# A change to a kernel

A Trainium2 kernel in raw Bass. Each change is traced through the code before it is run; then its result is given, and at the end why.

## The inputs

From the reference program:

~~~python
kernel_name = 'mk_vit_tower_d1_tok_img256_r4_ccaee5'
~~~

The reference program's inputs, by name, type and shape:

~~~text
x: float32 [4, 64, 56, 56]
L0_tok_w1: float32 [192, 64]
L0_tok_b1: float32 [192]
L0_tok_w2: float32 [64, 64]
L0_tok_b2: float32 [64]
L0_tok_pos_emb: float32 [7, 7]
L0_attn_Wq: float32 [64, 64]
L0_attn_Wk: float32 [64, 64]
L0_attn_Wv: float32 [64, 64]
L0_ffn_Wr: float32 [64, 8]
L0_ffn_br: float32 [8]
L0_ffn_W1: float32 [8, 64, 128]
L0_ffn_b1: float32 [8, 128]
L0_ffn_W2: float32 [8, 128, 64]
L0_ffn_b2: float32 [8, 64]
L0_ffn_gamma: float32 [64]
L0_ffn_beta: float32 [64]
~~~

## The kernel

This version passes the check below. Parts that the changes do not touch are left out, as marked.

~~~python
import math
import numpy as np
import concourse.bass as bass
from concourse import mybir
from contextlib import ExitStack
F32 = mybir.dt.float32
F16 = mybir.dt.float16
BF16 = mybir.dt.bfloat16
I32 = mybir.dt.int32
LOW = F16
ALU = mybir.AluOpType
ACT = mybir.ActivationFunctionType
AX = mybir.AxisListType
B, C, HT = 4, 64, 56
WS, NH = 4, 8
WT = WS * WS
NTOK = HT * HT
NW = HT // WS
NPAIR = NW * NW // 2
TILES = -(-NTOK // 128)
UT = 5
UPB = TILES // UT
UNITS = B * UPB
UP = UT * 4
UC = UP * WT
UTOK = UT * 128
HF = UTOK // 2
NE, NF = 8, 128
EPS = 1e-5
RW = HT + 2
RAWW = 6 + HT * RW + 2
KC = 512
NKC = 3
UPRIGHT = 12
REST = NTOK - 128 * UPRIGHT - KC * NKC
CAPACITY = float(math.ceil(B * NTOK * 1.25 / NE))
HEAD_ROWS = 20
C_ID, C_REP, C_HEAD, C_EDGE = 0, 128, 256, 264
C_RANK = C_EDGE + TILES * WT
C_DIAG = C_RANK + NE
C_END = C_DIAG + B
def constants():
    p = np.arange(128)
    c = np.zeros((128, C_END), np.float32)
    c[:, C_ID:C_ID + 128] = np.eye(128)
    m = np.arange(32)
    for j in range(4):
        c[:, C_REP + 32 * j:C_REP + 32 * j + 32] = (p[:, None] // 64 == m[None] // WT) & (p[:, None] % 64 // WT == j) & (p[:, None] % WT == m[None] % WT)
    c[:, C_HEAD:C_HEAD + NH] = p[:, None] % NH == np.arange(NH)[None]
    half = WS // 2
    edge = np.zeros((128, TILES, WT), np.float32)
    for t in range(TILES):
        for q in range(128):
            pair = 4 * t + q // 32
            if pair >= NPAIR:
                continue
            wi, wj = pair // (NW // 2), 2 * (pair % (NW // 2)) + q % 32 // 16
            qi, qj = q % WT // WS, q % WS
            for k in range(WT):
                ki, kj = k // WS, k % WS
                if (wi == NW - 1 and (qi >= half) != (ki >= half)) or (wj == NW - 1 and (qj >= half) != (kj >= half)):
                    edge[q, t, k] = -1e30
    c[:, C_EDGE:C_EDGE + TILES * WT] = edge.reshape(128, -1)
    c[:, C_RANK:C_RANK + NE] = NE - np.arange(NE)[None]
    c[:, C_DIAG:C_DIAG + B] = p[:, None] == np.arange(B)[None]
    return c
W_Q, W_K, W_V, W_O, W_BV, W_B2, W_POS, W_BQ, W_BK = 0, 128, 256, 384, 512, 576, 640, 656, 657
W_END = 658
def vit_tower(nc, x, wts, Wq, Wk, Wv, Wr, br, W1, b1_t, W2, fb2, gamma, beta, cst, out, tok):
    ctx = ExitStack()
    with ctx:
        def sb(name, shape, dt=F32):
            return ctx.enter_context(nc.sbuf_tensor(name, shape, dt))
        def sem(name):
            return ctx.enter_context(nc.semaphore(name))
        two = ctx.enter_context(nc.psum_tensor("banks34", [128, 1024], F32))
        bank = [two[:, 512 * (i - 3):512 * (i - 3) + 512] if i in (3, 4) else ctx.enter_context(nc.psum_tensor(f"bank{i}", [128, 512], F32)) for i in range(8)]
# ... lines 78 to 82 left out
        cs = sb("cs", [128, C_END])
        id16 = sb("id16", [128, 128], F16)
        bias = sb("bias", [128, TILES, WT])
# ... lines 86 to 94 left out
        ident = cs[:, C_ID:C_ID + 128]
        scr = sb("scr", [128, 22300])
        at = [0]
        def cut(n, dt=F32):
            words = n if dt in (F32, I32) else -(-n // 2)
            a = scr[:, at[0]:at[0] + words]
            at[0] += words
            assert at[0] <= 22300, at[0]
            return a if dt == F32 else a.bitcast(dt)
# ... lines 104 to 120 left out
        GROUP = 5
        NP = 2 * GROUP
        GROUPS = TILES // GROUP
        p32 = [cut(UTOK) for _ in range(NP)]
# ... lines 125 to 132 left out
        xt3 = [cut(384) for _ in range(2)]
        hs = [[cut(UTOK) for _ in range(2)] for _ in range(2)]
        y1 = cut(UT * C)
        yo = [cut(UT * C).rearrange("p (t c) -> p t c", c=C) for _ in range(2)]
        y2 = [cut(UT * C) for _ in range(2)]
        w2f = ln_q[:, 0:C]
        wd = cut(NE * (NF + 2 * C)).rearrange("p (e c) -> p e c", e=NE)
        w1d, w2d = wd[:, :, 0:NF], wd[:, :, NF:NF + 2 * C]
        b1d = cut(NE)
        pick = [cut(128) for _ in range(NE)]
        pick1 = [p32[e // 5][:, 128 * (e % 5):128 * (e % 5) + 128] for e in range(NE)]
        gelu1 = cut(1)
        gate = cut(2 * B)
        acc3t = cut(B)
        rt = cut(160)
        cf = cut(2 * B * NE * 2)
        ln_s3 = [ln_s, cut(6 * UT)]
        ln_c3 = [ln_c[:, :], cut(UT * C)]
        w1s = cut(B * 2 * NF).rearrange("p (n f) -> p n f", f=NF)
        w2s = cut(B * 2 * C).rearrange("p (n c) -> p n c", c=C)
        b1s = cut(B * 2)
        b2s = cut(B * C).rearrange("p (b c) -> p b c", c=C)
        wq2, wk2, wv2 = (sb(n, [64, 128]) for n in ("wq2", "wk2", "wv2"))
        an = sb("an", [128, 128])
# ... lines 157 to 162 left out
        ones = sb("ones", [128, 128])
        S = {n: sem(n) for n in (
            "consts_loaded",
            "win_weights_loaded",
            "glob_weights_loaded",
            "expert_weights_loaded",
            "band_ordered",
            "vector_chain",
            "scalar_chain",
# ... lines 172 to 218 left out
            "router_step_tensor",
            "logits_shifted",
            "router_exp_ready",
            "diagonal_ready",
            "diagonal_ready_vector",
            "expert_added",
            "gelu_loaded",
            "first_weights_ready",
            "second_weights_ready",
            "hidden_sums_ready",
            "hidden_ready",
# ... lines 230 to 241 left out
            def __init__(self, eng, name):
                self.eng, self.sem, self.n = eng, S[name], 0
            def __call__(self, ins, lag=0, meanwhile=None):
                self.n += 1
                ins.then_inc(self.sem, 1)
                if meanwhile:
                    meanwhile()
                if self.n > lag:
                    self.eng.wait_ge(self.sem, self.n - lag)
        def halves(ap):
            return ap.rearrange("p (n q) -> p n q", q=WT)
        def bc(ap, shape):
            return ap.to_broadcast(shape)
        def tk(ap, c=C):
            return ap.rearrange("p (t c) -> p t c", c=c)
        def unit_tiles(u):
            return slice(u * UT, u * UT + UT)
        PAIRS = UT * NKC
# ... lines 260 to 293 left out
        WRITES = {"E": 2, "M": 2, "L": 1, "Q": 1, "T": 1, "F": 1, "V": 0}
        WRITE_NS = {"E": 272, "M": 108, "L": 160, "Q": 410, "T": 350, "F": 550}
        READ_NS = {"E": 425, "M": 607, "L": 420, "Q": 900, "T": 450, "F": 1400}
# ... lines 297 to 318 left out
        STAGES = 6
        def unit_of(it, stage):
            u = it - stage
            return u if 0 <= u < UNITS else None
        def bands_needed(u):
            b, s_ = u // UPB, u % UPB
            return NW * b + min(NW, -(-UP * (s_ + 1) // (NW // 2)))
        def band_rows(u):
            s_ = u % UPB
            return list(range(8 * UT * s_ // NW, min(NW, 8 * UT * (s_ + 1) // NW)))
        def band(b, a_):
            return (out[b].rearrange("(a i b j) c -> a b i (j c)", a=NW, i=WS, b=NW)[a_],
                    tok[b].rearrange("(n i j) c -> n i (j c)", i=WS, j=WS)[a_ * NW:(a_ + 1) * NW])
        def out_bank(kind, i, n, part=0):
            return bank[bank_of[kind, i, n, part]]
        SIDES = ((0, 2), (1, 3, 4))
        SIDE_AT = (0, 256)
        def hidden_at(i):
            side = next(z for z in range(2) if i in SIDES[z])
            return SIDE_AT[side] + 128 * SIDES[side].index(i)
        def chosen(n):
            return bank[7 if n == 1 else 1]
        @block.sync
        def _(sp):
            def load_x(b):
                head = HEAD_ROWS if b == 0 else 0
                image = []
                for hf in range(2):
                    off = 4 * (1 - hf)
                    image.append(raw[b % 2][64 * hf:64 * hf + 64, off:off + HT * RW].rearrange("p (r c) -> p r c", c=RW))
                    if head:
                        sp.dma_start(image[hf][:, 0:head, 0:HT], x[b, :, 2:2 + head, :]).then_inc(S["image_head_loaded"], 16)
                for hf, im in enumerate(image):
                    sp.dma_start(im[:, head:HT - 2, 0:HT], x[b, :, 2 + head:HT, :]).then_inc(S[f"image_loaded{b % 2}"], 16)
                    sp.dma_start(im[:, HT - 2:HT, 0:HT], x[b, :, 0:2, :]).then_inc(S[f"image_loaded{b % 2}"], 16)
            sp.dma_start(wt[:, :], wts).then_inc(S["win_weights_loaded"], 16)
            load_x(0)
            load_x(1)
            for d, s in ((wq2, Wq), (wk2, Wk), (wv2, Wv)):
                for hf in range(2):
                    sp.dma_start(d[:, 64 * hf:64 * hf + 64], s).then_inc(S["glob_weights_loaded"], 16)
            sp.dma_start(wr[:, :], Wr).then_inc(S["glob_weights_loaded"], 16)
            sp.dma_start(brr[:, :], br.to_broadcast([B, NE])).then_inc(S["glob_weights_loaded"], 16)
            sp.dma_start(gar[:, :], gamma.to_broadcast([128, C])).then_inc(S["glob_weights_loaded"], 16)
            sp.dma_start(ber[:, :], beta.to_broadcast([128, C])).then_inc(S["glob_weights_loaded"], 16)
            for b in range(2, B):
                sp.wait_ge(S["band_ordered"], NW * (b - 1))
                load_x(b)
            sp.wait_ge(S["window_phase_done"], 1)
            for hf in range(2):
                sp.dma_start(w1d[64 * hf:64 * hf + 64], W1.rearrange("e d f -> d e f")).then_inc(S["expert_weights_loaded"], 16)
            sp.dma_start(w2d[:, :, 0:C], W2.rearrange("e f d -> f e d")).then_inc(S["expert_weights_loaded"], 16)
            sp.dma_start(b1d, b1_t).then_inc(S["expert_weights_loaded"], 16)
            sp.dma_start(w2d[:, :, C:2 * C], fb2.rearrange("(o e) d -> o e d", o=1).to_broadcast([128, NE, C])).then_inc(S["expert_weights_loaded"], 16)
            def bands(u):
                sp.wait_ge(S[f"tokens_out{u % 2}"], 16 * (u // 2 + 1))
                for a_ in band_rows(u)[0::2 if u == UNITS - 1 else 1]:
                    dst, src = band(u // UPB, a_)
                    sp.dma_start(dst, src).then_inc(S["out_stored"], 16)
            for u in range(UNITS):
                sp.wait_ge(S["out_ready"], u + 1)
                dst = tok[u // UPB].rearrange("(t p) c -> p t c", p=128)[:, u % UPB * UT:u % UPB * UT + UT, :]
                sp.dma_start(dst, yo[u % 2]).then_inc(S[f"tokens_out{u % 2}"], 16)
                if u >= 1:
                    bands(u - 1)
            bands(UNITS - 1)
            sp.wait_ge(S["out_stored"], 16 * B * NW)
# ... lines 386 to 388 left out
        def _(g):
# ... lines 390 to 415 left out
            def s_shift(u):
                g.wait_ge(S["scores_max_ready"], 2 * u + 2)
                s = s1.rearrange("p (n k) -> p n k", k=WT)
                g.tensor_tensor(s, s, bc(mx.rearrange("p (n o) -> p n o", o=1), [128, UT * NH, WT]), ALU.subtract).then_inc(S["scores_shifted"], 1)
                g.wait_ge(S["scores_shifted"], u + 1)
            def p_norm(u):
                g.wait_ge(S["win_exp_ready"], 2 * u + 2)
                g.tensor_tensor(pn.rearrange("p (n k) -> p n k", k=WT), pn.rearrange("p (n k) -> p n k", k=WT),
                                bc(rden.rearrange("p (n o) -> p n o", o=1), [128, UT * NH, WT]), ALU.mult).then_inc(S["win_probs_ready"], 1)
                g.wait_ge(S["win_probs_ready"], u + 1)
            def root(n, stats):
                var, y = (stats[:, k * UT:(k + 1) * UT] for k in (3, 4))
                g.wait_ge(S["variance_ready"], n + 1)
                g.tensor_tensor(y, var, nhalf[:, :], ALU.pow).then_inc(S["root_ready"], 1)
# ... lines 430 to 459 left out
            def add_beta(i):
                g.wait_ge(S["expert_input_ready"], i + 1)
                hu = h[:, unit_tiles(i), :]
                ch(g.tensor_tensor(hu, hu, bc(ber[:, :].rearrange("p (o c) -> p o c", o=1), [128, UT, C]), ALU.add))
# ... lines 464 to 471 left out
            def out_rest(u):
# ... lines 473 to 475 left out
                if u >= 2:
                    g.wait_ge(S[f"tokens_out{u % 2}"], 16 * (u // 2))
                g.tensor_tensor(yo[u % 2], y3, h[:, unit_tiles(u), :], ALU.add).then_inc(S["out_ready"], 1)
                g.wait_ge(S["out_ready"], u + 1)
            def add_second_bias(u):
                g.wait_ge(S["expert_input_transposed"], u + 1)
                g.wait_ge(S["second_weights_ready"], 2 * (u // UPB) + 2)
                x3u = x3[:, unit_tiles(u), :]
                g.tensor_tensor(x3u, x3u, bc(b2s[:, u // UPB, :].rearrange("p (o c) -> p o c", o=1), [128, UT, C]), ALU.add).then_inc(S["residual_biased"], 1)
            add_second_bias(0)
            add_second_bias(1)
# ... lines 487 to 494 left out
        def _(a):
# ... lines 496 to 500 left out
            def out_t_copy(u):
                a.wait_ge(S["win_out_transposed"], u + 1)
                if u >= 1:
                    a.wait_ge(S["projection_ready"], u)
                a.activation(ots, bank[7][:, 0:384], ACT.Copy).then_inc(S["win_out_t_copied"], 1)
# ... lines 506 to 513 left out
            def probs_t_copy(u):
                a.wait_ge(S["probs_transposed"], u + 1)
                if u >= 1:
                    a.wait_ge(S["win_out_ready"], u)
                a.activation(pts.rearrange("p n (w k) -> p n w k", k=WT)[:, :, 0::2, :],
                             two[:, 0:UTOK].rearrange("p (n w k) -> p n w k", w=2, k=WT), ACT.Copy).then_inc(S["probs_t_copied"], 1)
            def bias_keys(u):
                a.wait_ge(S["keys_projected"], u + 1)
                if u >= 1:
                    a.wait_ge(S["key_head_masked"], 8 * u)
                a.activation(kk, bank[1][:, 0:UC], ACT.Identity, bias=bkc).then_inc(S["keys_biased"], 1)
            def win_exp(u):
                a.wait_ge(S["scores_shifted"], u + 1)
                if u >= 1:
                    a.wait_ge(S["probs_transposed"], u)
                a.activation(pn, s1, ACT.Exp).then_inc(S["win_exp_ready"], 1)
            def tokens_t_copy(u):
                a.wait_ge(S["tokens_transposed"], u + 1)
                a.activation(xt[:, u * UTOK:(u + 1) * UTOK], bank[2][:, :].bitcast(F16)[:, 0:UTOK], ACT.Copy).then_inc(S["tokens_t_copied"], 1)
            def out_copy(u):
                a.wait_ge(S["win_out_ready"], u + 1)
                if u >= 1:
                    a.wait_ge(S["win_out_transposed"], u)
                a.activation(o[:, 0:UT * C], bank[0][:, 0:UT * C], ACT.Copy).then_inc(S["win_out_picked"], 1)
# ... lines 538 to 554 left out
            def q_high(i, hf):
                if i >= 3 and hf == 0:
                    a.wait_ge(S["energies_ready"], 2 * TILES * (i - 2))
                a.wait_ge(S["job_computed"], job_of["Q", i, hf, 0] + 1)
                a.activation(qh[i % 3][:, HF * hf:HF * hf + HF], out_bank("Q", i, hf)[:, 0:HF], ACT.Copy).then_inc(S["query_high"], 1)
            def unnorm(i):
                a.wait_ge(S["step_added"], (i + 1) * TILES)
                if i >= 1:
                    a.wait_ge(S["job_computed"], job_of["F", i - 1, 0, 0] + 1)
                for hf in range(2):
                    r = slice(64 * hf, 64 * hf + 64)
                    a.activation(un[r, HF * hf:HF * hf + HF], bank[4][r, 0:HF], ACT.Copy).then_inc(S["sums_copied"], 1)
            def exponentials(i, k):
                g = i * TILES + k
                if k == 0 and i >= 1:
                    unnorm(i - 1)
                if g >= NP:
                    a.wait_ge(S["step_added"], g - NP + 1)
                for hf in range(2):
                    a.wait_ge(S["energies_ready"], 2 * g + hf + 1)
                    a.activation(p32[g % NP][:, HF * hf:HF * hf + HF], out_bank("E", i, k, hf)[:, 0:HF], ACT.Exp, scale=sc[:, 1:2]).then_inc(S["exp_ready"], 1)
            for kind, i, n in global_work:
                if kind == "Q":
                    q_high(i, n)
                elif kind == "E":
                    exponentials(i, n)
            unnorm(UNITS - 1)
            def pick_expert(n, e0, e1):
                for e in range(e0, e1):
                    m = n * NE + e
                    if m >= 2 * NE:
                        a.wait_ge(S["expert_added"], m - NE + 1)
                    a.activation(pick[e], ident, ACT.Copy, scale=cf[:, m:m + 1]).then_inc(S["diagonal_ready"], 1)
            for j, (src, dst, n) in enumerate(((3, 4, NE), (3, 4, NE), (17, 18, 2))):
                a.wait_ge(S["logits_shifted"], j + 1)
                a.activation(rt[0:B, 8 * dst:8 * dst + n], rt[0:B, 8 * src:8 * src + n], ACT.Exp).then_inc(S["router_exp_ready"], 1)
            a.activation(gelu1, nhalf[:, 0:1], ACT.Gelu).then_inc(S["gelu_loaded"], 1)
            a.wait_ge(S["router_step_vector"], 4)
            pick_expert(0, 0, NE)
            for u in range(UNITS):
                a.wait_ge(S["expert_input_transposed"], u + 1)
                if u >= 2:
                    a.wait_ge(S["hidden_sums_ready"], 4 * (u - 1))
                a.activation(xt3[u % 2], bank[0][:, 0:384], ACT.Copy).then_inc(S["expert_input_t_copied"], 1)
                if u >= 2:
                    a.wait_ge(S["expert_out_ready"], u - 1)
                if u % UPB == 0:
                    a.wait_ge(S["first_weights_ready"], 2 * (u // UPB) + 2)
                for k in range(2):
                    for side in range(2):
                        n = 2 * k + side
                        a.wait_ge(S["hidden_sums_ready"], 4 * u + n + 1)
                        bk_ = 2 * (u // UPB) + k
                        c0, w = SIDE_AT[side], 128 * len(SIDES[side])
                        a.activation(hs[u % 2][k][:, c0:c0 + w], bank[2 + n][:, 0:w], ACT.Gelu, bias=b1s[:, bk_:bk_ + 1])\
                            .then_inc(S["hidden_ready"], 1)
                r = u % UPB
                if u // UPB + 1 < B and r < 4:
                    pick_expert(2 * (u // UPB) + 2 + r // 2, 4 * (r % 2), 4 * (r % 2) + 4)
            a.wait_ge(S[f"tokens_out{(UNITS - 1) % 2}"], 16 * ((UNITS - 1) // 2 + 1))
            for a_ in band_rows(UNITS - 1)[1::2]:
                dst, src = band(B - 1, a_)
                a.dma_start(dst, src).then_inc(S["out_stored"], 16)
        @block.tensor
        def _(t):
# ... lines 620 to 623 left out
            def keys(u):
                if u >= 1:
                    t.wait_ge(S["keys_biased"], u)
                t.matmul(bank[1][:, 0:UC], wkb, xw[:, u * UC:(u + 1) * UC], start=True, stop=True).then_inc(S["keys_projected"], 1)
            def queries(u):
                if u >= 3:
                    t.wait_ge(S["win_out_picked"], u - 2)
                t.matmul(bank[0][:, 0:UC], wqb, xw[:, u * UC:(u + 1) * UC], start=True, stop=True).then_inc(S["queries_projected"], 1)
# ... lines 632 to 664 left out
            def probs_turn(u):
                t.wait_ge(S["win_probs_ready"], u + 1)
                t.wait_ge(S["values_placed"], 4 * min(u + 2, UNITS))
                for i in range(UT):
                    l = t.transpose(bank[3 + i // 4][:, i % 4 * 128:i % 4 * 128 + 128], pn[:, i * 128:i * 128 + 128], ident)
                l.then_inc(S["probs_transposed"], 1)
# ... lines 671 to 690 left out
            def project(u):
                t.wait_ge(S["win_out_t_copied"], u + 1)
                for j in range(3):
                    l = t.matmul(bank[7][:, 128 * j:128 * j + 128], ots[:, 128 * j:128 * j + 128], w2b, start=True, stop=True)
                l.then_inc(S["projection_ready"], 1)
# ... lines 696 to 730 left out
            def q_proj(i, hf):
                bk_ = freed("Q", i, hf)
                c0 = i * UTOK + hf * HF
                for j in range(3):
                    l = t.matmul(bk_[:, 0:HF], a3[:, j, :], xt[:, c0:c0 + HF], start=j == 0, stop=j == 2)
                l.then_inc(S["job_computed"], 1)
# ... lines 737 to 745 left out
            def q_max_rest(i):
                bk_ = freed("L", i, 0)
                c0 = (i // UPB * TILES + UPRIGHT) * 128 + NKC * KC
                for tt in range(UT):
                    l = t.matmul(bk_[:, REST * tt:REST * tt + REST], qh[i % 3][64:128, tt * 128:tt * 128 + 128], xt[64:128, c0:c0 + REST], start=True, stop=True)
                l.then_inc(S["job_computed"], 1)
# ... lines 752 to 764 left out
            def finish(i):
                t.wait_ge(S["sums_copied"], 2 * i + 2)
                bk_ = freed("F", i, 0)
                for j in range(UT):
                    l = t.matmul(bk_[:, 66 * j:66 * j + 66], un[:, 128 * j:128 * j + 128], wvx[:, :], start=True, stop=True)
                l.then_inc(S["job_computed"], 1)
# ... lines 771 to 803 left out
            def keep_warm(bk_, n):
                for _ in range(n):
                    t.matmul(bk_[:, 0:HF], xt[:, 0:128], xt[:, 0:HF], start=True, stop=True)
# ... lines 807 to 810 left out
            for i in range(TILES):
# ... lines 812 to 814 left out
                l = t.matmul(bank[4][0:64, 383 + B:384 + B], x3[:, (B - 1) * TILES + i, :], ones[:, 0:1], start=i == 0, stop=i == TILES - 1)
            l.then_inc(S["router_step_tensor"], 1)
            t.wait_ge(S["router_step_vector"], 1)
            t.matmul(bank[6][0:B, 16:16 + NE], acc3t[0:64, :], wr[:, :], start=True, stop=True).then_inc(S["router_step_tensor"], 1)
            keep_warm(bank[2], 8)
            t.wait_ge(S["router_step_vector"], 2)
            t.matmul(bank[6][0:B, 32:32 + NE], ones[0:B, 0:B], rt[0:B, 0:NE], start=True, stop=True).then_inc(S["router_step_tensor"], 1)
            keep_warm(bank[2], 36)
            t.wait_ge(S["router_step_vector"], 3)
            t.matmul(bank[6][:, 64:64 + 4 * B * NE], ones[0:B, :], cf[0:B, :], start=True, stop=True).then_inc(S["router_step_tensor"], 1)
            def select(n, e0, e1):
                if n >= 2 and e0 == 0:
                    t.wait_ge(S["second_weights_ready"], n)
                for e in range(e0, e1):
                    if n == 1:
                        t.wait_ge(S["diagonal_ready_vector"], e + 1)
                    else:
                        t.wait_ge(S["diagonal_ready"], (n * NE if n == 0 else (n - 1) * NE) + e + 1)
                    t.matmul(chosen(n)[:, 0:NF + 2 * C], (pick1 if n == 1 else pick)[e], wd[:, e, :], start=e == 0, stop=e == NE - 1)\
                        .then_inc(S["expert_added"], 1)
            def second(u):
                if u >= 2:
                    t.wait_ge(S["expert_out_read"], u - 1)
                if u % UPB == 0:
                    t.wait_ge(S["second_weights_ready"], 2 * (u // UPB) + 2)
                t.wait_ge(S["hidden_ready"], 4 * u + 4)
                for i in range(UT):
                    for k in range(2):
                        l = t.matmul(bank[6 + u % 2][:, C * i:C * i + C], hs[u % 2][k][:, hidden_at(i):hidden_at(i) + 128],
                                     w2s[:, 2 * (u // UPB) + k, :], start=k == 0, stop=k == 1)
                l.then_inc(S["expert_out_ready"], 1)
            def turn(u):
                if u >= 1:
                    t.wait_ge(S["expert_input_t_copied"], u)
                for j, i in enumerate((0, 2, 3)):
                    pair = x3[:, u * UT + i:u * UT + i + 2, :].rearrange("p t c -> p (t c)")
                    l = t.transpose(bank[0][:, 128 * j:128 * j + 128], pair, ident)
                l.then_inc(S["expert_input_transposed"], 1)
            turn(0)
            t.wait_ge(S["expert_weights_loaded"], 16 * 5)
            select(0, 0, NE)
            select(1, 0, NE)
            for u in range(UNITS):
                if u + 1 < UNITS:
                    turn(u + 1)
                t.wait_ge(S["expert_input_t_copied"], u + 1)
                if u % UPB == 0:
                    t.wait_ge(S["first_weights_ready"], 2 * (u // UPB) + 2)
                for k in range(2):
                    for side in range(2):
                        n = 2 * k + side
                        if u >= 1:
                            t.wait_ge(S["hidden_ready"], 4 * (u - 1) + n + 1)
                        r, w = slice(64 * side, 64 * side + 64), 128 * len(SIDES[side])
                        t.matmul(bank[2 + n][:, 0:w], w1s[r, 2 * (u // UPB) + k, :], xt3[u % 2][r, 0:w], start=True, stop=True).then_inc(S["hidden_sums_ready"], 1)
                r = u % UPB
                if u // UPB + 1 < B and r >= 1:
                    select(2 * (u // UPB) + 2 + (r - 1) // 2, 4 * ((r - 1) % 2), 4 * ((r - 1) % 2) + 4)
                if u >= 1:
                    second(u - 1)
                else:
                    keep_warm(bank[6], 10)
            second(UNITS - 1)
        @block.vector
        def _(v_):
            v = v_
            ch = Chain(v, "vector_chain")
            NORM = 6
# ... lines 883 to 906 left out
            def split(src, dst, n):
                ch(v.tensor_copy(dst[:, :, 0:n], src[:, :, 0:n]))
                return v.tensor_tensor(dst[:, :, C:C + n], src[:, :, 0:n], dst[:, :, 0:n], ALU.subtract)
# ... lines 910 to 945 left out
            def score_max(u, part):
                v.wait_ge(S["vector_chain"], part)
                v.wait_ge(S["scores_max_ready"], 2 * u + 1)
                v.tensor_reduce(mx, s1.rearrange("p (n k) -> p n k", k=WT), AX.X, ALU.max).then_inc(S["scores_max_ready"], 1)
            def residual(u):
                v.wait_ge(S["projection_ready"], u + 1)
                hu = h[:, unit_tiles(u), :]
                v.tensor_tensor(hu, bank[7][:, 0:UT * C].rearrange("p (t c) -> p t c", c=C),
                                bc(b2r.rearrange("p (o c) -> p o c", o=1), [128, UT, C]), ALU.add).then_inc(S["residual_ready"], 1)
# ... lines 955 to 964 left out
            def head_key(u, hh):
                v.tensor_scalar(km[:, :, hh, :], halves(kk), cs[:, C_HEAD + hh:C_HEAD + hh + 1], None, ALU.mult).then_inc(S["key_head_masked"], 1)
# ... lines 967 to 1025 left out
            def q_low(i, hf):
                v.wait_ge(S["query_high"], 2 * i + hf + 1)
                c = slice(HF * hf, HF * hf + HF)
                v.tensor_tensor(ql[i % 3][:, c], out_bank("Q", i, hf)[:, 0:HF], qh[i % 3][:, c], ALU.subtract).then_inc(S["job_used"], 1)
            def k_max(i, n, side):
                v.wait_ge(S["job_computed"], job_of["M", i, n, side] + 1)
                if n == 0 and side == 0 and i >= 2:
                    v.wait_ge(S["maxima_ready"], i - 1)
                k = 2 * (n % NKC) + side
                v.tensor_reduce(mxk[i % 2][:, n // NKC, k:k + 1], out_bank("M", i, n, side)[:, 0:KC], AX.X, ALU.max).then_inc(S["job_used"], 1)
            def k_max_rest(i):
                v.wait_ge(S["job_computed"], job_of["L", i, 0, 0] + 1)
                v.tensor_reduce(mxk[i % 2][:, :, 2 * NKC:2 * NKC + 1], out_bank("L", i, 0)[:, 0:UT * REST].rearrange("p (t k) -> p t k", k=REST), AX.X, ALU.max)\
                    .then_inc(S["job_used"], 1)
            def q_shift(i, n):
                v.wait_ge(S["job_computed"], job_of["T", i, n, 0] + 1)
                c = slice(HF * n, HF * n + HF)
                v.tensor_tensor(qh[i % 3][32:64, c], out_bank("T", i, n)[32:64, 0:HF], qh[i % 3][32:64, c], ALU.add).then_inc(S["job_used"], 1)
# ... lines 1044 to 1060 left out
            def close_norm(i, j):
                norm_stage(UNITS + i, j, h[:, unit_tiles(i), :], x3[:, unit_tiles(i), :], i % UPB == UPB - 1, S["expert_input_ready"])
            def image_sums(b):
                v.wait_ge(S["expert_input_ready"], (b + 1) * UPB)
                ch(v.tensor_reduce(acc3[:, b, :], x3[:, b * TILES:(b + 1) * TILES, :].rearrange("p t c -> p c t"), AX.X, ALU.add))
# ... lines 1066 to 1088 left out
            v.wait_ge(S["router_step_tensor"], 1)
            v.tensor_scalar(acc3t[0:64, :], bank[4][0:64, 384:384 + B], 1.0 / NTOK, None, ALU.mult).then_inc(S["router_step_vector"], 1)
            v.wait_ge(S["router_step_tensor"], 2)
            R = lambda j, n=NE: rt[0:B, 8 * j:8 * j + n]
            ch(v.tensor_tensor(R(1), bank[6][0:B, 16:16 + NE], brr[:, :], ALU.add))
            def softmax(src, dst, k):
# ... lines 1095 to 1099 left out
                return v.tensor_scalar(dst, R(4), R(6, 1), None, ALU.mult)
            softmax(R(1), R(0), 1).then_inc(S["router_step_vector"], 1)
            v.wait_ge(S["router_step_tensor"], 3)
            ch(v.reciprocal(R(7), bank[6][0:B, 32:32 + NE]))
            ch(v.tensor_scalar(R(9), R(7), CAPACITY / NTOK, 1.0, ALU.mult, ALU.min))
# ... lines 1105 to 1108 left out
            for k in range(2):
                hot = R(12 + k)
                ch(v.scalar_tensor_tensor(R(14), R(1), R(10)[:, k:k + 1], rank, ALU.is_equal, ALU.mult))
                ch(v.tensor_reduce(R(15, 1), R(14), AX.X, ALU.max))
                ch(v.tensor_scalar(hot, rank, R(15, 1), None, ALU.is_equal))
                if k == 0:
                    ch(v.scalar_tensor_tensor(R(1), hot, -2.0, R(1), ALU.mult, ALU.add))
            v.tensor_scalar(R(17, 2), R(10)[:, 0:2], R(10)[:, 0:1], None, ALU.subtract).then_inc(S["logits_shifted"], 1)
            v.wait_ge(S["router_exp_ready"], 3)
            ch(v.tensor_reduce(R(5, 1), R(18, 2), AX.X, ALU.add))
            ch(v.reciprocal(R(6, 1), R(5, 1)))
            ch(v.tensor_scalar(R(19, 2), R(18, 2), R(6, 1), None, ALU.mult))
            hot2 = rt[0:B, 8 * 12:8 * 14]
            gated = rt[0:B, 8 * 14:8 * 16]
            ch(v.tensor_tensor(gated.rearrange("p (k e) -> p k e", k=2), hot2.rearrange("p (k e) -> p k e", k=2),
                               bc(R(19, 2).rearrange("p (k o) -> p k o", o=1), [B, 2, NE]), ALU.mult))
            cf4 = cf[0:B, :].rearrange("p (z b n) -> p z b n", z=2, b=B)
            diag = bc(cs[0:B, C_DIAG:C_DIAG + B].rearrange("p (b o) -> p b o", o=1), [B, B, 2 * NE])
            for z, part in enumerate((hot2, gated)):
                l = v.tensor_tensor(cf4[:, z], bc(part.rearrange("p (o n) -> p o n", o=1), [B, B, 2 * NE]), diag, ALU.mult)
                if z == 0:
                    ch(l)
                else:
                    l.then_inc(S["router_step_vector"], 1)
            v.wait_ge(S["router_step_tensor"], 4)
            v.tensor_copy(cf[:, :], bank[6][:, 64:64 + 4 * B * NE]).then_inc(S["router_step_vector"], 1)
            v.wait_ge(S["router_step_vector"], 4)
            cz = cf[:, :].rearrange("p (z n e) -> p z n e", z=2, e=NE)
            v.wait_ge(S["step_added"], UNITS * TILES)
            for e in range(NE):
                v.tensor_scalar(pick1[e], ident, cf[:, NE + e:NE + e + 1], None, ALU.mult).then_inc(S["diagonal_ready_vector"], 1)
            v.wait_ge(S["expert_weights_loaded"], 16 * 5)
            ch(v.tensor_reduce(gate, cz[:, 1], AX.X, ALU.add), 1)
            picked = w2f.rearrange("p (n e) -> p n e", e=NE)
            ch(v.tensor_tensor(picked, cz[:, 0], bc(b1d.rearrange("p (o e) -> p o e", o=1), [128, 2 * B, NE]), ALU.mult))
            ch(v.tensor_reduce(b1s, picked, AX.X, ALU.add))
            def choose(n):
                v.wait_ge(S["expert_added"], NE * n + NE)
                b2_ = b2s[:, n // 2, :]
                w1p, w2p, b2p, gt = chosen(n)[:, 0:128], chosen(n)[:, 128:192], chosen(n)[:, 192:256], gate[:, n:n + 1]
                v.tensor_copy(w1s[:, n, :], w1p).then_inc(S["first_weights_ready"], 1)
                if n % 2 == 0:
                    ch(v.tensor_scalar(b2_, b2p, gt, None, ALU.mult))
                else:
                    ch(v.scalar_tensor_tensor(b2_, b2p, gt, b2_, ALU.mult, ALU.add))
                v.wait_ge(S["first_weights_ready"], n + 1)
                v.tensor_scalar(w2s[:, n, :], w2p, gt, None, ALU.mult).then_inc(S["second_weights_ready"], 1)
            choose(0)
            choose(1)
            def norm_tail(u):
                y = ln_s3[u % 2][:, 4 * UT:5 * UT]
                v.wait_ge(S["root_ready"], 2 * UNITS + u + 1)
                if u >= 2:
                    v.wait_ge(S["out_ready"], u - 1)
                v.tensor_tensor(tk(y2[u % 2]), tk(ln_c3[u % 2]), bc(y.rearrange("p (t o) -> p t o", o=1), [128, UT, C]), ALU.mult)\
                    .then_inc(S["out_normed"], 1)
            for u in range(UNITS):
                r = u % UPB
                if u // UPB + 1 < B and r in (1, 3):
                    choose(2 * (u // UPB) + 2 + r // 2)
                v.wait_ge(S["expert_out_ready"], u + 1)
                v.wait_ge(S["residual_biased"], u + 1)
                y3 = tk(y1)
# ... lines 1172 to 1182 left out
                ch(v.tensor_reduce(q, q3, AX.X, ALU.add))
                v.tensor_scalar(var, q, 1.0 / C, EPS, ALU.mult, ALU.add).then_inc(S["variance_ready"], 1)
            norm_tail(UNITS - 1)
_W = ["x", "wts", "Wq", "Wk", "Wv", "Wr", "br", "W1", "b1_t", "W2", "fb2", "gamma", "beta", "cst"]
def kernel(**i):
    import concourse.bacc as bacc
    from concourse.bass_utils import run_bass_kernel_spmd as run
    a = {k: np.asarray(v) for k, v in i.items()}
    w1 = a["L0_tok_w1"].reshape(C, 3, C)
    b1 = a["L0_tok_b1"].reshape(C, 3)
    he = np.arange(C).reshape(C // NH, NH).T.reshape(-1)
    wts = np.zeros((128, W_END), a["x"].dtype)
    for hf in range(2):
        r = slice(64 * hf, 64 * hf + 64)
        for c, m in ((W_Q, w1[:, 0]), (W_K, w1[:, 1]), (W_O, a["L0_tok_w2"])):
            wts[r, c + 64 * hf:c + 64 * hf + 64] = m.T
        wts[r, W_BQ], wts[r, W_BK] = b1[:, 0], b1[:, 1]
        heads = w1[he, 2].T.reshape(C, 4, 2, 8)
        for odd in range(2):
            wts[r, W_V + 64 * odd + 32 * hf:W_V + 64 * odd + 32 * hf + 32] = heads[:, :, odd].reshape(C, 32)
            wts[64 * odd:64 * odd + 64, W_BV + 32 * hf:W_BV + 32 * hf + 32] = b1[he, 2].reshape(4, 2, 8)[:, odd].reshape(32)
    wts[:, W_B2:W_B2 + C] = a["L0_tok_b2"]
    for q in range(WT):
        wts[q::WT, W_POS:W_POS + WT] = a["L0_tok_pos_emb"][3 - q // WS:7 - q // WS, 3 - q % WS:7 - q % WS].reshape(-1)
    given = {
        "x": a["x"], "wts": wts, "Wq": a["L0_attn_Wq"], "Wk": a["L0_attn_Wk"], "Wv": a["L0_attn_Wv"],
        "Wr": a["L0_ffn_Wr"], "br": a["L0_ffn_br"].reshape(1, NE), "W1": a["L0_ffn_W1"], "b1_t": a["L0_ffn_b1"].T, "W2": a["L0_ffn_W2"],
        "fb2": a["L0_ffn_b2"], "gamma": a["L0_ffn_gamma"].reshape(1, C), "beta": a["L0_ffn_beta"].reshape(1, C), "cst": constants(),
    }
    nc = bacc.Bacc("TRN2", target_bir_lowering=False, num_devices=1)
    arrays, args = {}, []
    for name in _W:
        arrays[f"in_{name}"] = np.ascontiguousarray(given[name])
        args.append(nc.dram_tensor(f"in_{name}", arrays[f"in_{name}"].shape, mybir.dt.from_np(arrays[f"in_{name}"].dtype), kind="ExternalInput").ap())
    args.append(nc.dram_tensor("out", (B, NTOK, C), F32, kind="ExternalOutput").ap())
    args.append(nc.dram_tensor("tokens", (B, TILES * 128, C), F32, kind="Internal").ap())
    vit_tower(nc, *args)
    r = run(nc, [arrays], core_ids=[0])
    return r.results[0]["out"]
~~~

## The check

Each version is built for the chip and then run in the instruction-level simulator with its race detector on. The run must end, and the outputs must be finite and agree with the reference within bounds. A version can fail by a data race, a semaphore race, a deadlock, NaN or inf, wrong values, a read of memory that it has not written, or a refusal by the build. The simulator fills memory that was never written with NaN and refuses most reads of bytes that still belong to an earlier tile.

## Change 1, to the kernel above

~~~diff
--- before.py
+++ after.py
@@ -66,7 +66,9 @@
     return c
 W_Q, W_K, W_V, W_O, W_BV, W_B2, W_POS, W_BQ, W_BK = 0, 128, 256, 384, 512, 576, 640, 656, 657
 W_END = 658
-def vit_tower(nc, x, wts, Wq, Wk, Wv, Wr, br, W1, b1_t, W2, fb2, gamma, beta, cst, out, tok):
+X_W1, X_W2, X_B2, X_B1 = 0, NF, NF + C, NF + 2 * C
+X_END = NF + 2 * C + 1
+def vit_tower(nc, x, wts, Wq, Wk, Wv, Wr, br, experts, gamma, beta, cst, out, tok):
     ctx = ExitStack()
     with ctx:
         def sb(name, shape, dt=F32):
@@ -136,21 +138,16 @@
         yo = [cut(UT * C).rearrange("p (t c) -> p t c", c=C) for _ in range(2)]
         y2 = [cut(UT * C) for _ in range(2)]
         w2f = ln_q[:, 0:C]
-        wd = cut(NE * (NF + 2 * C)).rearrange("p (e c) -> p e c", e=NE)
-        w1d, w2d = wd[:, :, 0:NF], wd[:, :, NF:NF + 2 * C]
-        b1d = cut(NE)
-        pick = [cut(128) for _ in range(NE)]
-        pick1 = [p32[e // 5][:, 128 * (e % 5):128 * (e % 5) + 128] for e in range(NE)]
+        chosen = cut(2 * B * X_END).rearrange("p (n c) -> p n c", c=X_END)
+        chosen_at = sb("chosen_at", [B, 2], I32)
         gelu1 = cut(1)
         gate = cut(2 * B)
         acc3t = cut(B)
         rt = cut(160)
-        cf = cut(2 * B * NE * 2)
+        gates = cut(2 * B)
         ln_s3 = [ln_s, cut(6 * UT)]
         ln_c3 = [ln_c[:, :], cut(UT * C)]
-        w1s = cut(B * 2 * NF).rearrange("p (n f) -> p n f", f=NF)
         w2s = cut(B * 2 * C).rearrange("p (n c) -> p n c", c=C)
-        b1s = cut(B * 2)
         b2s = cut(B * C).rearrange("p (b c) -> p b c", c=C)
         wq2, wk2, wv2 = (sb(n, [64, 128]) for n in ("wq2", "wk2", "wv2"))
         an = sb("an", [128, 128])
@@ -165,7 +162,8 @@
             "consts_loaded",
             "win_weights_loaded",
             "glob_weights_loaded",
-            "expert_weights_loaded",
+            "expert_loaded0", "expert_loaded1", "expert_loaded2", "expert_loaded3",
+            "expert_chosen",
             "band_ordered",
             "vector_chain",
             "scalar_chain",
@@ -219,11 +217,7 @@
             "router_step_tensor",
             "logits_shifted",
             "router_exp_ready",
-            "diagonal_ready",
-            "diagonal_ready_vector",
-            "expert_added",
             "gelu_loaded",
-            "first_weights_ready",
             "second_weights_ready",
             "hidden_sums_ready",
             "hidden_ready",
@@ -336,8 +330,6 @@
         def hidden_at(i):
             side = next(z for z in range(2) if i in SIDES[z])
             return SIDE_AT[side] + 128 * SIDES[side].index(i)
-        def chosen(n):
-            return bank[7 if n == 1 else 1]
         @block.sync
         def _(sp):
             def load_x(b):
@@ -365,11 +357,11 @@
                 sp.wait_ge(S["band_ordered"], NW * (b - 1))
                 load_x(b)
             sp.wait_ge(S["window_phase_done"], 1)
-            for hf in range(2):
-                sp.dma_start(w1d[64 * hf:64 * hf + 64], W1.rearrange("e d f -> d e f")).then_inc(S["expert_weights_loaded"], 16)
-            sp.dma_start(w2d[:, :, 0:C], W2.rearrange("e f d -> f e d")).then_inc(S["expert_weights_loaded"], 16)
-            sp.dma_start(b1d, b1_t).then_inc(S["expert_weights_loaded"], 16)
-            sp.dma_start(w2d[:, :, C:2 * C], fb2.rearrange("(o e) d -> o e d", o=1).to_broadcast([128, NE, C])).then_inc(S["expert_weights_loaded"], 16)
+            sp.wait_ge(S["expert_chosen"], 2)
+            for b in range(B):
+                for k in range(2):
+                    e = sp.value_load(chosen_at[b:b + 1, k:k + 1], min_val=0, max_val=NE - 1)
+                    sp.dma_start(chosen[:, 2 * b + k, :], experts[bass.ds(e, 1)].rearrange("e p c -> p (e c)")).then_inc(S[f"expert_loaded{b}"], 16)
             def bands(u):
                 sp.wait_ge(S[f"tokens_out{u % 2}"], 16 * (u // 2 + 1))
                 for a_ in band_rows(u)[0::2 if u == UNITS - 1 else 1]:
@@ -479,7 +471,7 @@
                 g.wait_ge(S["out_ready"], u + 1)
             def add_second_bias(u):
                 g.wait_ge(S["expert_input_transposed"], u + 1)
-                g.wait_ge(S["second_weights_ready"], 2 * (u // UPB) + 2)
+                g.wait_ge(S["second_weights_ready"], 3 * (u // UPB) + 3)
                 x3u = x3[:, unit_tiles(u), :]
                 g.tensor_tensor(x3u, x3u, bc(b2s[:, u // UPB, :].rearrange("p (o c) -> p o c", o=1), [128, UT, C]), ALU.add).then_inc(S["residual_biased"], 1)
             add_second_bias(0)
@@ -579,18 +571,10 @@
                 elif kind == "E":
                     exponentials(i, n)
             unnorm(UNITS - 1)
-            def pick_expert(n, e0, e1):
-                for e in range(e0, e1):
-                    m = n * NE + e
-                    if m >= 2 * NE:
-                        a.wait_ge(S["expert_added"], m - NE + 1)
-                    a.activation(pick[e], ident, ACT.Copy, scale=cf[:, m:m + 1]).then_inc(S["diagonal_ready"], 1)
             for j, (src, dst, n) in enumerate(((3, 4, NE), (3, 4, NE), (17, 18, 2))):
                 a.wait_ge(S["logits_shifted"], j + 1)
                 a.activation(rt[0:B, 8 * dst:8 * dst + n], rt[0:B, 8 * src:8 * src + n], ACT.Exp).then_inc(S["router_exp_ready"], 1)
             a.activation(gelu1, nhalf[:, 0:1], ACT.Gelu).then_inc(S["gelu_loaded"], 1)
-            a.wait_ge(S["router_step_vector"], 4)
-            pick_expert(0, 0, NE)
             for u in range(UNITS):
                 a.wait_ge(S["expert_input_transposed"], u + 1)
                 if u >= 2:
@@ -598,19 +582,14 @@
                 a.activation(xt3[u % 2], bank[0][:, 0:384], ACT.Copy).then_inc(S["expert_input_t_copied"], 1)
                 if u >= 2:
                     a.wait_ge(S["expert_out_ready"], u - 1)
-                if u % UPB == 0:
-                    a.wait_ge(S["first_weights_ready"], 2 * (u // UPB) + 2)
                 for k in range(2):
                     for side in range(2):
                         n = 2 * k + side
                         a.wait_ge(S["hidden_sums_ready"], 4 * u + n + 1)
                         bk_ = 2 * (u // UPB) + k
                         c0, w = SIDE_AT[side], 128 * len(SIDES[side])
-                        a.activation(hs[u % 2][k][:, c0:c0 + w], bank[2 + n][:, 0:w], ACT.Gelu, bias=b1s[:, bk_:bk_ + 1])\
+                        a.activation(hs[u % 2][k][:, c0:c0 + w], bank[2 + n][:, 0:w], ACT.Gelu, bias=chosen[:, bk_, X_B1:X_B1 + 1])\
                             .then_inc(S["hidden_ready"], 1)
-                r = u % UPB
-                if u // UPB + 1 < B and r < 4:
-                    pick_expert(2 * (u // UPB) + 2 + r // 2, 4 * (r % 2), 4 * (r % 2) + 4)
             a.wait_ge(S[f"tokens_out{(UNITS - 1) % 2}"], 16 * ((UNITS - 1) // 2 + 1))
             for a_ in band_rows(UNITS - 1)[1::2]:
                 dst, src = band(B - 1, a_)
@@ -821,22 +800,12 @@
             t.matmul(bank[6][0:B, 32:32 + NE], ones[0:B, 0:B], rt[0:B, 0:NE], start=True, stop=True).then_inc(S["router_step_tensor"], 1)
             keep_warm(bank[2], 36)
             t.wait_ge(S["router_step_vector"], 3)
-            t.matmul(bank[6][:, 64:64 + 4 * B * NE], ones[0:B, :], cf[0:B, :], start=True, stop=True).then_inc(S["router_step_tensor"], 1)
-            def select(n, e0, e1):
-                if n >= 2 and e0 == 0:
-                    t.wait_ge(S["second_weights_ready"], n)
-                for e in range(e0, e1):
-                    if n == 1:
-                        t.wait_ge(S["diagonal_ready_vector"], e + 1)
-                    else:
-                        t.wait_ge(S["diagonal_ready"], (n * NE if n == 0 else (n - 1) * NE) + e + 1)
-                    t.matmul(chosen(n)[:, 0:NF + 2 * C], (pick1 if n == 1 else pick)[e], wd[:, e, :], start=e == 0, stop=e == NE - 1)\
-                        .then_inc(S["expert_added"], 1)
+            t.matmul(bank[6][:, 64:64 + 2 * B], ones[0:B, :], gates[0:B, :], start=True, stop=True).then_inc(S["router_step_tensor"], 1)
             def second(u):
                 if u >= 2:
                     t.wait_ge(S["expert_out_read"], u - 1)
                 if u % UPB == 0:
-                    t.wait_ge(S["second_weights_ready"], 2 * (u // UPB) + 2)
+                    t.wait_ge(S["second_weights_ready"], 3 * (u // UPB) + 3)
                 t.wait_ge(S["hidden_ready"], 4 * u + 4)
                 for i in range(UT):
                     for k in range(2):
@@ -851,29 +820,23 @@
                     l = t.transpose(bank[0][:, 128 * j:128 * j + 128], pair, ident)
                 l.then_inc(S["expert_input_transposed"], 1)
             turn(0)
-            t.wait_ge(S["expert_weights_loaded"], 16 * 5)
-            select(0, 0, NE)
-            select(1, 0, NE)
             for u in range(UNITS):
                 if u + 1 < UNITS:
                     turn(u + 1)
                 t.wait_ge(S["expert_input_t_copied"], u + 1)
                 if u % UPB == 0:
-                    t.wait_ge(S["first_weights_ready"], 2 * (u // UPB) + 2)
+                    t.wait_ge(S[f"expert_loaded{u // UPB}"], 32)
                 for k in range(2):
                     for side in range(2):
                         n = 2 * k + side
                         if u >= 1:
                             t.wait_ge(S["hidden_ready"], 4 * (u - 1) + n + 1)
                         r, w = slice(64 * side, 64 * side + 64), 128 * len(SIDES[side])
-                        t.matmul(bank[2 + n][:, 0:w], w1s[r, 2 * (u // UPB) + k, :], xt3[u % 2][r, 0:w], start=True, stop=True).then_inc(S["hidden_sums_ready"], 1)
-                r = u % UPB
-                if u // UPB + 1 < B and r >= 1:
-                    select(2 * (u // UPB) + 2 + (r - 1) // 2, 4 * ((r - 1) % 2), 4 * ((r - 1) % 2) + 4)
+                        t.matmul(bank[2 + n][:, 0:w], chosen[r, 2 * (u // UPB) + k, X_W1:X_W1 + NF], xt3[u % 2][r, 0:w], start=True, stop=True).then_inc(S["hidden_sums_ready"], 1)
                 if u >= 1:
                     second(u - 1)
                 else:
-                    keep_warm(bank[6], 10)
+                    keep_warm(bank[1], 10)
             second(UNITS - 1)
         @block.vector
         def _(v_):
@@ -1110,51 +1073,33 @@
                 hot = R(12 + k)
                 ch(v.scalar_tensor_tensor(R(14), R(1), R(10)[:, k:k + 1], rank, ALU.is_equal, ALU.mult))
                 ch(v.tensor_reduce(R(15, 1), R(14), AX.X, ALU.max))
-                ch(v.tensor_scalar(hot, rank, R(15, 1), None, ALU.is_equal))
+                v.tensor_scalar(chosen_at[:, k:k + 1], R(15, 1), -1.0, float(NE), ALU.mult, ALU.add).then_inc(S["expert_chosen"], 1)
                 if k == 0:
+                    ch(v.tensor_scalar(hot, rank, R(15, 1), None, ALU.is_equal))
                     ch(v.scalar_tensor_tensor(R(1), hot, -2.0, R(1), ALU.mult, ALU.add))
             v.tensor_scalar(R(17, 2), R(10)[:, 0:2], R(10)[:, 0:1], None, ALU.subtract).then_inc(S["logits_shifted"], 1)
             v.wait_ge(S["router_exp_ready"], 3)
             ch(v.tensor_reduce(R(5, 1), R(18, 2), AX.X, ALU.add))
             ch(v.reciprocal(R(6, 1), R(5, 1)))
             ch(v.tensor_scalar(R(19, 2), R(18, 2), R(6, 1), None, ALU.mult))
-            hot2 = rt[0:B, 8 * 12:8 * 14]
-            gated = rt[0:B, 8 * 14:8 * 16]
-            ch(v.tensor_tensor(gated.rearrange("p (k e) -> p k e", k=2), hot2.rearrange("p (k e) -> p k e", k=2),
-                               bc(R(19, 2).rearrange("p (k o) -> p k o", o=1), [B, 2, NE]), ALU.mult))
-            cf4 = cf[0:B, :].rearrange("p (z b n) -> p z b n", z=2, b=B)
-            diag = bc(cs[0:B, C_DIAG:C_DIAG + B].rearrange("p (b o) -> p b o", o=1), [B, B, 2 * NE])
-            for z, part in enumerate((hot2, gated)):
-                l = v.tensor_tensor(cf4[:, z], bc(part.rearrange("p (o n) -> p o n", o=1), [B, B, 2 * NE]), diag, ALU.mult)
-                if z == 0:
-                    ch(l)
-                else:
-                    l.then_inc(S["router_step_vector"], 1)
+            diag = bc(cs[0:B, C_DIAG:C_DIAG + B].rearrange("p (b o) -> p b o", o=1), [B, B, 2])
+            v.tensor_tensor(gates[0:B, :].rearrange("p (b k) -> p b k", k=2), bc(R(19, 2).rearrange("p (o k) -> p o k", o=1), [B, B, 2]), diag, ALU.mult)\
+                .then_inc(S["router_step_vector"], 1)
             v.wait_ge(S["router_step_tensor"], 4)
-            v.tensor_copy(cf[:, :], bank[6][:, 64:64 + 4 * B * NE]).then_inc(S["router_step_vector"], 1)
-            v.wait_ge(S["router_step_vector"], 4)
-            cz = cf[:, :].rearrange("p (z n e) -> p z n e", z=2, e=NE)
-            v.wait_ge(S["step_added"], UNITS * TILES)
-            for e in range(NE):
-                v.tensor_scalar(pick1[e], ident, cf[:, NE + e:NE + e + 1], None, ALU.mult).then_inc(S["diagonal_ready_vector"], 1)
-            v.wait_ge(S["expert_weights_loaded"], 16 * 5)
-            ch(v.tensor_reduce(gate, cz[:, 1], AX.X, ALU.add), 1)
-            picked = w2f.rearrange("p (n e) -> p n e", e=NE)
-            ch(v.tensor_tensor(picked, cz[:, 0], bc(b1d.rearrange("p (o e) -> p o e", o=1), [128, 2 * B, NE]), ALU.mult))
-            ch(v.tensor_reduce(b1s, picked, AX.X, ALU.add))
-            def choose(n):
-                v.wait_ge(S["expert_added"], NE * n + NE)
-                b2_ = b2s[:, n // 2, :]
-                w1p, w2p, b2p, gt = chosen(n)[:, 0:128], chosen(n)[:, 128:192], chosen(n)[:, 192:256], gate[:, n:n + 1]
-                v.tensor_copy(w1s[:, n, :], w1p).then_inc(S["first_weights_ready"], 1)
-                if n % 2 == 0:
-                    ch(v.tensor_scalar(b2_, b2p, gt, None, ALU.mult))
-                else:
-                    ch(v.scalar_tensor_tensor(b2_, b2p, gt, b2_, ALU.mult, ALU.add))
-                v.wait_ge(S["first_weights_ready"], n + 1)
-                v.tensor_scalar(w2s[:, n, :], w2p, gt, None, ALU.mult).then_inc(S["second_weights_ready"], 1)
-            choose(0)
-            choose(1)
+            ch(v.tensor_copy(gate, bank[6][:, 64:64 + 2 * B]))
+            def weigh(b):
+                v.wait_ge(S[f"expert_loaded{b}"], 32)
+                b2_ = b2s[:, b, :]
+                for k in range(2):
+                    n = 2 * b + k
+                    gt = gate[:, n:n + 1]
+                    b2p = chosen[:, n, X_B2:X_B2 + C]
+                    if k == 0:
+                        ch(v.tensor_scalar(b2_, b2p, gt, None, ALU.mult))
+                    else:
+                        v.scalar_tensor_tensor(b2_, b2p, gt, b2_, ALU.mult, ALU.add).then_inc(S["second_weights_ready"], 1)
+                    v.tensor_scalar(w2s[:, n, :], chosen[:, n, X_W2:X_W2 + C], gt, None, ALU.mult).then_inc(S["second_weights_ready"], 1)
+            weigh(0)
             def norm_tail(u):
                 y = ln_s3[u % 2][:, 4 * UT:5 * UT]
                 v.wait_ge(S["root_ready"], 2 * UNITS + u + 1)
@@ -1163,9 +1108,8 @@
                 v.tensor_tensor(tk(y2[u % 2]), tk(ln_c3[u % 2]), bc(y.rearrange("p (t o) -> p t o", o=1), [128, UT, C]), ALU.mult)\
                     .then_inc(S["out_normed"], 1)
             for u in range(UNITS):
-                r = u % UPB
-                if u // UPB + 1 < B and r in (1, 3):
-                    choose(2 * (u // UPB) + 2 + r // 2)
+                if u // UPB + 1 < B and u % UPB == 2:
+                    weigh(u // UPB + 1)
                 v.wait_ge(S["expert_out_ready"], u + 1)
                 v.wait_ge(S["residual_biased"], u + 1)
                 y3 = tk(y1)
@@ -1183,7 +1127,7 @@
                 ch(v.tensor_reduce(q, q3, AX.X, ALU.add))
                 v.tensor_scalar(var, q, 1.0 / C, EPS, ALU.mult, ALU.add).then_inc(S["variance_ready"], 1)
             norm_tail(UNITS - 1)
-_W = ["x", "wts", "Wq", "Wk", "Wv", "Wr", "br", "W1", "b1_t", "W2", "fb2", "gamma", "beta", "cst"]
+_W = ["x", "wts", "Wq", "Wk", "Wv", "Wr", "br", "experts", "gamma", "beta", "cst"]
 def kernel(**i):
     import concourse.bacc as bacc
     from concourse.bass_utils import run_bass_kernel_spmd as run
@@ -1204,10 +1148,15 @@
     wts[:, W_B2:W_B2 + C] = a["L0_tok_b2"]
     for q in range(WT):
         wts[q::WT, W_POS:W_POS + WT] = a["L0_tok_pos_emb"][3 - q // WS:7 - q // WS, 3 - q % WS:7 - q % WS].reshape(-1)
+    experts = np.zeros((NE, 128, X_END), a["x"].dtype)
+    for hf in range(2):
+        experts[:, 64 * hf:64 * hf + 64, X_W1:X_W1 + NF] = a["L0_ffn_W1"]
+    experts[:, :, X_W2:X_W2 + C] = a["L0_ffn_W2"]
+    experts[:, :, X_B2:X_B2 + C] = a["L0_ffn_b2"][:, None, :]
+    experts[:, :, X_B1] = a["L0_ffn_b1"]
     given = {
         "x": a["x"], "wts": wts, "Wq": a["L0_attn_Wq"], "Wk": a["L0_attn_Wk"], "Wv": a["L0_attn_Wv"],
-        "Wr": a["L0_ffn_Wr"], "br": a["L0_ffn_br"].reshape(1, NE), "W1": a["L0_ffn_W1"], "b1_t": a["L0_ffn_b1"].T, "W2": a["L0_ffn_W2"],
-        "fb2": a["L0_ffn_b2"], "gamma": a["L0_ffn_gamma"].reshape(1, C), "beta": a["L0_ffn_beta"].reshape(1, C), "cst": constants(),
+        "Wr": a["L0_ffn_Wr"], "br": a["L0_ffn_br"].reshape(1, NE), "experts": experts, "gamma": a["L0_ffn_gamma"].reshape(1, C), "beta": a["L0_ffn_beta"].reshape(1, C), "cst": constants(),
     }
     nc = bacc.Bacc("TRN2", target_bir_lowering=False, num_devices=1)
     arrays, args = {}, []
~~~

### Trace

1. The hunks, in order.
 - Constants `X_W1, X_W2, X_B2, X_B1` = 0, 128, 192, 256, with `X_END` = 257. The signature takes one `experts` tensor.
 - Scratch: `wd`, `b1d`, `pick`, `pick1`, `cf`, `w1s`, `b1s` go. `chosen` [128, 8, 257], `gates` (8 words) and a separate I32 `chosen_at` [4, 2] come.
 - Semaphores: five go (`expert_weights_loaded`, two diagonal ones, `expert_added`, `first_weights_ready`). Five come (`expert_loaded0..3`, `expert_chosen`).
 - The function `chosen(n)` on banks 7 and 1 goes.
 - Sync: waits for `expert_chosen`, then eight register loads and eight DMAs indexed by them.
 - Gpsimd: the threshold becomes `3 * (u // UPB) + 3`.
 - Scalar: `pick_expert` and two waits go. The Gelu bias is read from `chosen`.
 - Tensor: `select` goes, the gate matmul shrinks to 8 columns, hidden matmuls read `chosen`, and the warming matmuls move from bank 6 to bank 1.
 - Vector: indices, `gates`, `gate`, and `weigh(b)` in place of `choose(n)`.
 - Host: `experts` is packed.

2. Host layout. `experts[:, 64*hf:64*hf+64, 0:128]` takes W1 [8, 64, 128] in both halves. W2 [8, 128, 64] goes to columns 128..191, b2 is broadcast over rows to 192..255, and b1 [8, 128] goes to column 256. All 257 columns of all 128 rows are written. `NF` and `C` are defined above the new constants.

3. Is the index right? `rank` is `NE - arange`, so 8..1. `R(15, 1)` is the largest rank whose value in `R(1)` equals the k-th top value, and `R(15)*-1 + 8` is the expert number 0..7. The values are small integers, exact in fp32 and in I32. The producing `tensor_reduce` is inside `ch`, so its completion is awaited before the index instruction reads R(15). For k=0, `hot` is still formed and subtracts 2 at the chosen expert. For k=1, `hot` would have no reader, since `hot2` is gone.

4. Can the k=1 reduce overwrite R(15) while the k=0 index instruction still reads it? Between them lie three chained Vector operations (`hot`, the R(1) update, the R(14) product), each awaited before the next is issued. The Trainium skill calls the VectorE queue strict FIFO. The k=0 read precedes those completions.

5. Index to Sync. Both writes to `chosen_at` carry `then_inc(S["expert_chosen"], 1)`, and Sync waits for 2, the total. `value_load` then reads rows 0..3, columns 0..1, all written. The source `experts[bass.ds(e, 1)]` is [1, 128, 257]; `"e p c -> p (e c)"` folds a size-one dim and gives [128, 257], matching `chosen[:, 2*b+k, :]`. The bounds 0..7 match NE. The partition is dim 0 on the SBUF side. A register-indexed source is a plain copy with no cast, which Sync may issue.

6. DMA counts. Each `expert_loaded{b}` gets two DMAs of 16. Every wait on it is for 32. The Trainium skill warns that partial counts of two in-flight DMAs sharing a semaphore prove nothing; 32 is the full sum, so both have landed.

7. Could Sync's new wait close a cycle? All image and attention-weight loads precede it, and the output loop follows it. The Vector index instructions need `router_step_tensor` 3, which depends on PE and ACT but on none of the later Sync work. The third `logits_shifted` comes after the indices and does not wait for Sync.

8. Router counts. `router_step_vector` receives acc3t → 1, softmax → 2, `gates` → 3. PE waits for 1, 2, 3. Both waits for 4 are removed, along with the copy that produced 4. `router_step_tensor` reaches 4 with the gate matmul, and Vector waits for 4 before copying bank 6.

9. Gate arithmetic. `gates[p, b, k] = R(19)[p, k] * (p == b)`, shape [4, 4, 2]. `ones[0:4, :]` transposed times it gives every partition `R(19)[b, k]` at column 2b+k. `gate` takes columns 64..71 under `ch`, so its later use as a pointer scalar is awaited. That matters because the Trainium skill reports stale reads of a [P,1] scalar without a wait.

10. `weigh(0)`: the k=0 bias is chained; w2s n=0 → count 1; the k=1 bias reads the awaited b2_ → 2; w2s n=1 → 3. For b=1 the counts are 4, 5, 6; for b=3 they end at 12. PE and Gpsimd wait for 3, 6, 9, 12. Only Vector increments, and the k=0 bias completed earlier through `ch`. Each threshold covers both `b2s` writes and both `w2s` writes.

11. Lateness of `weigh(b+1)`. It runs at u = 2, 7, 12, before that trip waits for `expert_out_ready`. The former second `choose` ran at u = 3, 8, 13. `add_second_bias` for unit 5 therefore finds its count sooner than before. Its loop is among the left-out lines, but it gains no later dependency. `expert_loaded1` depends only on Sync DMAs already issued.

12. Scalar lost `first_weights_ready`. Does the bias read of `chosen[:, bk_, 256]` have an order? PE at u=0, 5, 10, 15 does `t.wait_ge(S[f"expert_loaded{u // UPB}"], 32)`, then the hidden matmul increments `hidden_sums_ready`. Scalar waits for `4*u + n + 1` before each Gelu. For u=5, n=0, 21 comes only after that PE wait.

13. Hidden matmul operands: `chosen[r, n, 0:128]` and `xt3[u % 2][r, 0:w]` share start partition 0 or 64, both fp32. Output widths are 256 and 384 in banks 2..5, each within one bank.

14. Bank 6: the gate copy reads it. `second(0)` writes it only after `second_weights_ready` 3, whose increments follow the awaited gate copy. Had warming stayed on 6 at u=0, it could have met that copy; it now goes to bank 1. Bank 1's earlier Scalar reads precede `expert_input_t_copied` 1 in that FIFO, and earlier Vector reads precede `router_step_vector` 3; PE has awaited both. Bank 7 first returns in `second(1)`, later still.

15. Removed `step_added` wait on Vector: it guarded `pick1` inside `p32`. No new line writes `p32`. The write to `w2f` is gone as well.

16. Space. Dropped words: 2048 + 8 + 1024 + 128 + 1024 + 8 = 4240. Added: 2056 + 8 = 2064. `scr` stays at 22300, and `chosen` occupies exactly what `wd` plus `b1d` did. `chosen_at` adds 8 bytes per partition before padding. Could the later pieces, moved down, meet a live window buffer? `gate`, `rt`, `acc3t`, `gates`, `w2s`, `b2s` are written in the router or after it, beyond the whole global phase. `norm_stage` is left out, so nothing is rested on it. `chosen` is loaded only after `window_phase_done` is awaited.

17. Weighing. No fault follows from the printed lines. The riskiest new access is the register-indexed load of `chosen`, closed by `sp.wait_ge(S["expert_chosen"], 2)` before it and by the waits for 32 after it. Residual doubt sits in the builder's folding of the dynamic size-one dim and in the shifted scratch. The forecast is a pass.

Verdict before the run: it passes the check (chance of passing: 84 in 100).

### Result

The version passed the check. It also gave the right result on a Trainium2 chip.

## Why change 1 passed

A near version failed with a data race:

~~~text
PsumBankConflict: PSUM bank conflict (core 0): PE WRITE(bank6) and the earlier DVE READ(bank6) both use PSUM bank 6, partitions 0-31, and nothing orders them: the earlier instruction is DVE instruction #1537 and engine PE is only synchronized with DVE instructions through #1536.
Prior Instruction I-17081 : DVE TensorCopy wait:S[router_step_tensor]>=4 out=[dt.float32@scr_set+16505:[[22300, 128], [1, 8]]] in=[dt.float32@bank6_set+64:[[512, 128], [1, 8]]]  update:S[vector_chain]++1
[cut]
~~~

From that version to this one:

~~~diff
--- before.py
+++ after.py
@@ -837,5 +837,5 @@
                     second(u - 1)
                 else:
-                    keep_warm(bank[6], 10)
+                    keep_warm(bank[1], 10)
             second(UNITS - 1)
         @block.vector
@@ -1075,6 +1075,6 @@
                 ch(v.tensor_reduce(R(15, 1), R(14), AX.X, ALU.max))
                 v.tensor_scalar(chosen_at[:, k:k + 1], R(15, 1), -1.0, float(NE), ALU.mult, ALU.add).then_inc(S["expert_chosen"], 1)
-                ch(v.tensor_scalar(hot, rank, R(15, 1), None, ALU.is_equal))
                 if k == 0:
+                    ch(v.tensor_scalar(hot, rank, R(15, 1), None, ALU.is_equal))
                     ch(v.scalar_tensor_tensor(R(1), hot, -2.0, R(1), ALU.mult, ALU.add))
             v.tensor_scalar(R(17, 2), R(10)[:, 0:2], R(10)[:, 0:1], None, ALU.subtract).then_inc(S["logits_shifted"], 1)
~~~

The place most easily broken is the warming matmuls at u=0. In the near version PE issues `keep_warm(bank[6], 10)` after `turn`, the wait on `expert_loaded0` and the hidden matmuls. Vector's `ch(v.tensor_copy(gate, bank[6][:, 64:64 + 2 * B]))` reads bank 6 once `router_step_tensor` reaches 4. PE's next wait on an increment that follows the copy is `second_weights_ready` in `second(0)`, which comes after the warming. The message says so: the TensorCopy updates `vector_chain`, and PE is synchronized with Vector only through #1536, one instruction short of #1537. PE's write and Vector's read then share bank 6 with no order.

Deleting `choose` and `select` removed the old order: PE waited for `first_weights_ready` 2, incremented after the copy out of bank 6 on Vector. `keep_warm(bank[1], 10)` writes another bank, and `second(0)` returns to bank 6 only after `second_weights_ready` 3, whose increments follow the chained copy. The rule comes from the message, and a skill page states it too: two engines must not use one bank and quadrant unordered.

The second differing hunk only drops `hot` for k=1, which nothing reads once `hot2` is gone.

The trace in hindsight. Step 14 decided it: it names the gate copy, the warming matmuls and the move to bank 1, and orders `second(0)` behind `second_weights_ready` 3. Its closing of bank 1 for earlier Vector reads, by `router_step_vector` 3, agrees with Vector's queue order, though the earlier users of bank 1 are partly in left-out lines. Step 16's sums recount: 4240 words dropped, 2064 added, `chosen` 2056 equal to `wd` plus `b1d`. The result settles its doubt on the shifted scratch and step 17's on the dynamic one-row fold, and the chip run agrees. Steps 11 and 16 touched left-out lines and said so.

To carry over. When a change deletes producer and consumer stages, list the waits that went with them, and check each PSUM bank that filler matmuls write against the last read of that bank by another engine.
